# First version of a hand-synchronised, software-pipelined three-layer block: mixture-of-experts FFN, gated attention-like mixer, FFN again, over eight batches

A Trainium2 kernel in raw Bass, reviewed for correctness before it was run.

## The reference

~~~python
import numpy as np
import jax
import jax.numpy as jnp
def _softmax(x, axis=-1):
    return jax.nn.softmax(x, axis=axis)
def _gelu(x):
    return jax.nn.gelu(x, approximate=True)
def _silu(x):
    return jax.nn.silu(x)
def _sigmoid(x):
    return jax.nn.sigmoid(x)
def _layernorm(x, axis=-1, eps=1e-05):
    m = jnp.mean(x, axis=axis, keepdims=True)
    v = jnp.var(x, axis=axis, keepdims=True)
    return (x - m) / jnp.sqrt(v + eps)
def _scatter_add(tgt, idx, src, axis=0):
    return tgt.at[idx].add(src)
def _segment_sum(src, seg, n):
    return jax.ops.segment_sum(src, seg, n)
kernel_name = 'mk_macaron_d1_jaxref_r8_b4f904'
def setup_inputs(seed: int=0):
    np.random.seed(seed)
    _w = jnp.asarray
    def _L0_attn_setup():
        import jax, jax.numpy as jnp
        import numpy as np
        B_, T_, D_ = (8, 512, 128)
        def _reference_tuple_inner(u, WA, WB, WAf, WBf, w1, w2, b, Wc):
            bsz, seq_len, _ = u.shape
            xf = jnp.concatenate([u[:, :1], jnp.einsum('btd,ed->bte', u[:, 1:], WB)], axis=1)
            xb = jnp.concatenate([jnp.einsum('btd,ed->bte', u[:, 1:], WBf), u[:, -1:]], axis=1)
            gamma = jax.nn.sigmoid(xf @ w1.T + xb @ w2.T + b)
            y = gamma * (xf + xb) + (1.0 - gamma) * u
            final_output = jax.nn.sigmoid(y @ Wc.T).reshape(bsz, seq_len)
            return (y, gamma, final_output)
        key = jax.random.key(seed)
        ks = jax.random.split(key, 9)
        s = 1.0 / np.sqrt(D_)
        return {'u': jax.random.normal(ks[0], (B_, T_, D_), dtype=jnp.float32), 'WA': jax.random.uniform(ks[1], (D_, D_), jnp.float32, -s, s), 'WB': jax.random.uniform(ks[2], (D_, D_), jnp.float32, -s, s), 'WAf': jax.random.uniform(ks[3], (D_, D_), jnp.float32, -s, s), 'WBf': jax.random.uniform(ks[4], (D_, D_), jnp.float32, -s, s), 'w1': jax.random.uniform(ks[5], (1, D_), jnp.float32, -s, s), 'w2': jax.random.uniform(ks[6], (1, D_), jnp.float32, -s, s), 'b': jnp.zeros((1,), dtype=jnp.float32), 'Wc': jax.random.uniform(ks[7], (1, D_), jnp.float32, -s, s)}
    _L0_attn_in = _L0_attn_setup()
    def _L0_ffn_setup():
        import jax, jax.numpy as jnp
        import numpy as np
        TOP_K = 8
        key = jax.random.key(seed)
        ks = jax.random.split(key, 6)
        B, S, D, F, E = (2, 128, 128, 64, 64)
        x = jax.random.normal(ks[0], (B, S, D), dtype=jnp.float32)
        centroids = jax.random.normal(ks[1], (E, D), dtype=jnp.float32) * 0.05
        expert_biases = jnp.zeros((E,), dtype=jnp.float32)
        Ws_up = jax.random.normal(ks[2], (D, F), dtype=jnp.float32) / np.sqrt(D)
        Ws_down = jax.random.normal(ks[3], (F, D), dtype=jnp.float32) / np.sqrt(F)
        W_up = jax.random.normal(ks[4], (E, D, F), dtype=jnp.float32) / np.sqrt(D)
        W_down = jax.random.normal(ks[5], (E, F, D), dtype=jnp.float32) / np.sqrt(F)
        return {'x': x, 'centroids': centroids, 'expert_biases': expert_biases, 'Ws_up': Ws_up, 'Ws_down': Ws_down, 'W_up': W_up, 'W_down': W_down}
    _L0_ffn_in = _L0_ffn_setup()
    _d = {'L0_attn_u': _L0_attn_in['u'], 'L0_attn_WA': _L0_attn_in['WA'], 'L0_attn_WB': _L0_attn_in['WB'], 'L0_attn_WAf': _L0_attn_in['WAf'], 'L0_attn_WBf': _L0_attn_in['WBf'], 'L0_attn_w1': _L0_attn_in['w1'], 'L0_attn_w2': _L0_attn_in['w2'], 'L0_attn_b': _L0_attn_in['b'], 'L0_attn_Wc': _L0_attn_in['Wc'], 'L0_ffn_centroids': _L0_ffn_in['centroids'], 'L0_ffn_expert_biases': _L0_ffn_in['expert_biases'], 'L0_ffn_Ws_up': _L0_ffn_in['Ws_up'], 'L0_ffn_Ws_down': _L0_ffn_in['Ws_down'], 'L0_ffn_W_up': _L0_ffn_in['W_up'], 'L0_ffn_W_down': _L0_ffn_in['W_down']}
    _x0 = _d['L0_attn_u']
    _d['L0_attn_u'] = jax.random.normal(jax.random.fold_in(jax.random.key(seed), 1), (8, 512, 128), dtype=_x0.dtype)
    del _x0
    return _d
def reference(L0_attn_u, L0_attn_WA, L0_attn_WB, L0_attn_WAf, L0_attn_WBf, L0_attn_w1, L0_attn_w2, L0_attn_b, L0_attn_Wc, L0_ffn_centroids, L0_ffn_expert_biases, L0_ffn_Ws_up, L0_ffn_Ws_down, L0_ffn_W_up, L0_ffn_W_down):
    def _L0_attn_ref(u, WA, WB, WAf, WBf, w1, w2, b, Wc):
        import jax, jax.numpy as jnp
        import numpy as np
        B_, T_, D_ = (8, 512, 128)
        def _reference_tuple_inner(u, WA, WB, WAf, WBf, w1, w2, b, Wc):
            bsz, seq_len, _ = u.shape
            xf = jnp.concatenate([u[:, :1], jnp.einsum('btd,ed->bte', u[:, 1:], WB)], axis=1)
            xb = jnp.concatenate([jnp.einsum('btd,ed->bte', u[:, 1:], WBf), u[:, -1:]], axis=1)
            gamma = jax.nn.sigmoid(xf @ w1.T + xb @ w2.T + b)
            y = gamma * (xf + xb) + (1.0 - gamma) * u
            final_output = jax.nn.sigmoid(y @ Wc.T).reshape(bsz, seq_len)
            return (y, gamma, final_output)
        return _reference_tuple_inner(u, WA, WB, WAf, WBf, w1, w2, b, Wc)[0]
    def _L0_ffn_ref(x, centroids, expert_biases, Ws_up, Ws_down, W_up, W_down):
        import jax, jax.numpy as jnp
        import numpy as np
        TOP_K = 8
        B, S, D = x.shape
        E = centroids.shape[0]
        T = B * S
        xf = x.reshape(T, D)
        shared = jax.nn.silu(xf @ Ws_up) @ Ws_down
        aff = xf @ centroids.T
        biased = aff + expert_biases
        _, idx = jax.lax.top_k(biased, TOP_K)
        sel = jnp.take_along_axis(aff, idx, axis=1)
        w = jax.nn.sigmoid(sel)
        w = w / (jnp.sum(w, axis=-1, keepdims=True) + 1e-08)
        cw = jnp.zeros((T, E), dtype=x.dtype).at[jnp.arange(T)[:, None], idx].add(w)
        h = jax.nn.silu(jnp.einsum('td,edf->etf', xf, W_up))
        y = jnp.einsum('etf,efd->etd', h, W_down)
        routed = jnp.einsum('etd,te->td', y, cw)
        return (shared + routed).reshape(B, S, D)
    x = L0_attn_u
    x = x + 0.5 * _L0_ffn_ref(_layernorm(x, axis=-1), L0_ffn_centroids, L0_ffn_expert_biases, L0_ffn_Ws_up, L0_ffn_Ws_down, L0_ffn_W_up, L0_ffn_W_down)
    x = x + _L0_attn_ref(_layernorm(x, axis=-1), L0_attn_WA, L0_attn_WB, L0_attn_WAf, L0_attn_WBf, L0_attn_w1, L0_attn_w2, L0_attn_b, L0_attn_Wc)
    x = x + 0.5 * _L0_ffn_ref(_layernorm(x, axis=-1), L0_ffn_centroids, L0_ffn_expert_biases, L0_ffn_Ws_up, L0_ffn_Ws_down, L0_ffn_W_up, L0_ffn_W_down)
    return x
_drawn_inputs = setup_inputs
def setup_inputs(seed=0):
    import zlib
    import numpy as np
    out = dict(_drawn_inputs(seed))
    spreads = {'L0_ffn_expert_biases': (0.0, 0.1)}
    factors = {}
    for name, (base, spread) in spreads.items():
        noise = np.random.default_rng([zlib.crc32(name.encode()), seed]).standard_normal(out[name].shape)
        drawn = base * np.exp(spread * noise) if base else spread * noise
        out[name] = jnp.asarray(drawn.astype(out[name].dtype))
    for name, factor in factors.items():
        out[name] = (out[name] * factor).astype(out[name].dtype)
    return out
~~~

## The kernel

A first version; none has passed the check yet.

The kernel runs sixteen FFN phases back to back, interleaving the first FFN of one batch with the second FFN of another, so that TensorE always has expert tiles to work on. LayerNorm, routing, the mixer and the stores are slotted into the 34 tile steps of each phase by the `AT_*` tables. Products use an fp32r high/low split with three matmuls, and a four-deep PSUM ring carries up, silu, gate, split and down. Weight splitting is done in four pieces, with the down weights split during phase 0 so that the first phase can start early.

~~~python
from contextlib import ExitStack
import concourse.bass as bass
from concourse import mybir
B, T, D = 8, 512, 128
E, F, TOPK = 64, 64, 8
P = 128
NB = T // P
R = P // E
NJ = F // R
NSH = 2
NT = NJ + NSH
HT = T // (2 * NSH)
RING = 4
NHALF = NT // 2
AW = D + 2
AS = 256
NPIECE = 4
JP = NJ // NPIECE
LN_EPS = 1e-5
SUM_EPS = 1e-8
TAKEN = -3.0e38
class Phase:
    def __init__(self, p, q, at, prep=None, norm0=None, mid=None, norm2=None, keep=None, post=None, first=False):
        self.p, self.q, self.at, self.first = p, q, at, first
        self.prep, self.norm0, self.mid, self.norm2, self.keep, self.post = prep, norm0, mid, norm2, keep, post
PREP = ("x_t", "x_hi", "x_lo", "aff", "sig", "bias", "max", "take", "gate", "sum", "eps", "inv", "cw", "cw_t", "cw_copy")
MID = ("y_t", "x1", "u_stat", "u_aggr", "u_rstd", "u_norm", "xu", "u_t", "u_hi", "u_lo",
       "attn", "tanh", "gamma", "t1", "x2")
def slots(names, tiles):
    return dict(zip(names, tiles))
AT_FIRST = {
    **slots(("stat0", "aggr0", "rstd0", "norm0"), (1, 3, 4, 6)),
    **slots(PREP, (9, 10, 11, 14, 15, 16, 17, 18, 19, 20, 21, 22, 23, 26, 27)),
}
AT_MID_PREP = {
    "y": 4,
    **slots(MID, (6, 7, 8, 9, 9, 10, 11, 12, 13, 14, 15, 16, 16, 17, 17)),
    **slots(("stat2", "aggr2", "rstd2", "norm2"), (18, 19, 19, 20)),
    **slots(PREP, (22, 23, 23, 25, 26, 26, 27, 27, 28, 28, 29, 29, 29, 31, 32)),
}
AT_SECOND = {**AT_MID_PREP, "keep": 24, **slots(("stat0", "aggr0", "rstd0", "norm0"), (24, 25, 30, 32))}
AT_STEADY_A = {
    "y": 4, "aggr2": 0, "rstd2": 1, "norm2": 3, "y_t": 6, "out": 7,
    **slots(PREP, (8, 9, 10, 13, 14, 15, 16, 17, 18, 19, 20, 21, 21, 24, 25)),
    "keep": 11, **slots(("stat0", "aggr0", "rstd0", "norm0"), (23, 25, 26, 29)),
}
AT_STEADY_B = {
    "y": 4,
    **slots(PREP, (1, 2, 3, 6, 7, 8, 9, 10, 11, 12, 14, 15, 15, 18, 19)),
    **slots(MID, (12, 13, 14, 16, 17, 19, 20, 22, 23, 24, 27, 28, 28, 29, 31)),
    "stat2": 33,
}
AT_LAST = {"y": 4, "y_t": 6, "out": 7, "keep": 9}
def over_phases(eng, phase):
    phase(Phase(0, 0, AT_FIRST, norm0=1, prep=(0, 0, 1), first=True))
    phase(Phase(1, 1, AT_SECOND, mid=0, norm2=0, prep=(1, 2, 0), keep=0, norm0=2))
    phase(Phase(2, 0, AT_STEADY_B, prep=(1, 0, 2), mid=1))
    with eng.Fori(2, B - 1) as c:
        phase(Phase(2 * c - 1, 1, AT_STEADY_A, norm2=c - 1, post=c - 2, prep=(c, 2, c - 1), keep=c - 1, norm0=c + 1))
        phase(Phase(2 * c, 0, AT_STEADY_B, prep=(c, 0, c + 1), mid=c))
    c = B - 1
    at = {k: v for k, v in AT_STEADY_A.items() if k not in ("stat0", "aggr0", "rstd0", "norm0")}
    phase(Phase(2 * c - 1, 1, at, norm2=c - 1, post=c - 2, prep=(c, 2, c - 1), keep=c - 1))
    phase(Phase(2 * c, 0, AT_MID_PREP, mid=c, norm2=c, prep=(c, 2, c)))
    phase(Phase(2 * c + 1, 1, AT_LAST, post=c - 1, keep=c))
def build(nc, x, ident_in, cent_t, ebias, ws_up, ws_down, w_up, w_down, wb, wb_t, wbf, wbf_t, w1, w2, b_in, out):
    fp32, fp32r = mybir.dt.float32, mybir.dt.float32r
    ALU, ACT, AX = mybir.AluOpType, mybir.ActivationFunctionType, mybir.AxisListType
    ctx = ExitStack()
    with ctx:
        def sb(name, shape, dt=fp32):
            return ctx.enter_context(nc.sbuf_tensor(name, shape, dt))
        def sem(name):
            return ctx.enter_context(nc.semaphore(name))
        wu_raw, wd_raw = sb("wu_raw", [P, NJ, P]), sb("wd_raw", [P, NJ, P])
        wu_hi, wu_lo = sb("wu_hi", [P, NJ, P], fp32r), sb("wu_lo", [P, NJ, P], fp32r)
        wd_hi, wd_lo = sb("wd_hi", [P, NJ, P], fp32r), sb("wd_lo", [P, NJ, P], fp32r)
        SU, SDL, SDH = 0, 3 * F, 3 * F + D
        CE = SDH + D
        A1, A2 = CE + E, CE + E + AW
        I1, I2 = A2 + AW, A2 + 2 * AW
        SW = I2 + AW
        sm_raw = sb("sm_raw", [P, SW])
        sm_hi, sm_lo = sb("sm_hi", [P, SW], fp32r), sb("sm_lo", [P, SW], fp32r)
        wb_sb, wbf_sb = sb("wb_sb", [P, P]), sb("wbf_sb", [P, P])
        ident = sb("ident", [P, P])
        bias_b = sb("bias_b", [P, E])
        b_col, b_half = sb("b_col", [P, 1]), sb("b_half", [P, 1])
        neg_half = sb("neg_half", [P, NB])
        x_hi = [sb(f"x_hi{q}", [P, T], fp32r) for q in range(2)]
        x_lo = [sb(f"x_lo{q}", [P, T], fp32r) for q in range(2)]
        cw = [sb(f"cw{q}", [P, T]) for q in range(2)]
        gated = sb("gated", [P, RING, T])
        g_hi, g_lo = sb("g_hi", [P, RING, T], fp32r), sb("g_lo", [P, RING, T], fp32r)
        x_in, x_res = sb("x_in", [P, NB, D]), sb("x_res", [P, NB, D])
        x1, x2, x2_kept = sb("x1", [P, NB, D]), sb("x2", [P, NB, D]), sb("x2_kept", [P, NB, D])
        out_sb = sb("out_sb", [P, NB, D])
        normed = [sb(f"normed{k}", [P, NB, D]) for k in range(3)]
        xu, t1 = sb("xu", [P, NB, D]), sb("t1", [P, NB, D])
        y_sb = sb("y_sb", [P, T])
        stats = [sb(f"stats{k}", [P, NB, 6]) for k in range(3)]
        mv = [sb(f"mv{k}", [P, NB, 2]) for k in range(3)]
        var_eps = [sb(f"var_eps{k}", [P, NB]) for k in range(3)]
        rstd = [sb(f"rstd{k}", [P, NB]) for k in range(3)]
        th, gamma = sb("th", [P, NB]), sb("gamma", [P, NB])
        u_hi, u_lo = sb("u_hi", [P, T + 2], fp32r), sb("u_lo", [P, T + 2], fp32r)
        e0_hi, e0_lo = sb("e0_hi", [P, P], fp32r), sb("e0_lo", [P, P], fp32r)
        e1_hi, e1_lo = sb("e1_hi", [P, P], fp32r), sb("e1_lo", [P, P], fp32r)
        sig, biased, taken = sb("sig", [P, NB, E]), sb("biased", [P, NB, E]), sb("taken", [P, NB, E])
        top = sb("top", [P, NB, TOPK])
        w_sel, w_dup = sb("w_sel", [P, NB, E]), sb("w_dup", [P, NB, E, R])
        w_sum, w_eps, w_inv = sb("w_sum", [P, NB]), sb("w_eps", [P, NB]), sb("w_inv", [P, NB])
        up = [ctx.enter_context(nc.psum_tensor(f"up{i}", [P, T], fp32)) for i in range(RING)]
        y_ps = [ctx.enter_context(nc.psum_tensor(f"y{q}", [P, T], fp32)) for q in range(2)]
        side = ctx.enter_context(nc.psum_tensor("side", [P, 2 * T], fp32))
        side0, side1 = side[:, 0:T], side[:, T:2 * T]
        att = side[:, :].rearrange("p (n c) -> p n c", c=AS)
        side0_rows = side0.rearrange("p (n d) -> p n d", n=NB)
        small_in = [sem(f"small_in{i}") for i in range(3)]
        wu_in, wd_in = [sem(f"wu_in{i}") for i in range(NPIECE)], [sem(f"wd_in{i}") for i in range(NPIECE)]
        consts_set, v_done, sm_hi_done, sm_lo_done = (sem(s) for s in ("consts_set", "v_done", "sm_hi_done", "sm_lo_done"))
        v_copied, half_b_done = sem("v_copied"), sem("half_b_done")
        w_hi_done, w_lo_done = sem("w_hi_done"), sem("w_lo_done")
        up_done, silu_done, gate_done, hi_done = (sem(s) for s in ("up_done", "silu_done", "gate_done", "hi_done"))
        lo_done = [sem("lo_done_vector"), sem("lo_done_pool")]
        y_done, y_copied, y_turned = sem("y_done"), sem("y_copied"), sem("y_turned")
        x_in_done, x_res_done, out_stored = sem("x_in_done"), sem("x_res_done"), sem("out_stored")
        stat_done, mv_done = [sem(f"stat_done{k}") for k in range(3)], [sem(f"mv_done{k}") for k in range(3)]
        eps_done, rstd_done = [sem(f"eps_done{k}") for k in range(3)], [sem(f"rstd_done{k}") for k in range(3)]
        norm_done = [sem(f"norm_done{k}") for k in range(3)]
        def pair(name):
            return [sem(f"{name}{q}") for q in range(2)]
        x_turned, x_hi_done, x_lo_done, aff_done = pair("x_turned"), pair("x_hi_done"), pair("x_lo_done"), pair("aff_done")
        sig_done, bias_done, top_done, taken_done = pair("sig_done"), pair("bias_done"), pair("top_done"), pair("taken_done")
        sel_done, sum_done, sum_eps_done, inv_done = pair("sel_done"), pair("sum_done"), pair("sum_eps_done"), pair("inv_done")
        dup_done, cw_turned, cw_done = pair("dup_done"), pair("cw_turned"), pair("cw_done")
        x1_done, xu_done, u_turned, u_hi_done, u_lo_done = (sem(s) for s in ("x1_done", "xu_done", "u_turned", "u_hi_done", "u_lo_done"))
        att_done, tanh_done, gamma_done, t1_done = (sem(s) for s in ("att_done", "tanh_done", "gamma_done", "t1_done"))
        x2_done, kept_done, out_done = sem("x2_done"), sem("kept_done"), sem("out_done")
        norm_from = [x_in, x1, x2]
        norm_from_done = [None, x1_done, x2_done]
        def ring(q, t):
            return (NT * q + t) % RING
        def before(q, t):
            return (0, q, t) if t >= 0 else (1, 1 - q, t + NT)
        def width(t):
            return T if t < NJ else HT
        def rows(ap, n):
            return ap[:, n * P:(n + 1) * P]
        block = ctx.enter_context(nc.Block())
        @block.sync
        def _(sp):
            def rows_of(dram, c):
                return dram[bass.ds(c, 1), :, :].rearrange("o (n p) d -> p (o n) d", p=P)
            def load_x(c, wait=True):
                if wait:
                    sp.wait_ge(norm_done[0], c)
                sp.dma_start(x_in[:, :, :], rows_of(x, c)).then_inc(x_in_done, 16)
            def load_res(c, wait=True):
                if wait:
                    sp.wait_ge(x1_done, c)
                sp.dma_start(x_res[:, :, :], rows_of(x, c)).then_inc(x_res_done, 16)
            def store(c):
                sp.wait_ge(out_done, c + 1)
                sp.dma_start(rows_of(out, c), out_sb[:, :, :]).then_inc(out_stored, 16)
            load_x(0, wait=False)
            sp.dma_start(sm_raw[:, CE:CE + E], cent_t).then_inc(small_in[0], 16)
            sp.dma_start(ident[:, :], ident_in).then_inc(small_in[0], 16)
            sp.dma_start(bias_b[:, :], ebias.partition_broadcast(P)).then_inc(small_in[0], 16)
            for i in range(NPIECE):
                js = slice(i * JP, (i + 1) * JP)
                sp.dma_start(wu_raw[:, js, :], w_up[:, js, :]).then_inc(wu_in[i], 16)
            load_x(1)
            load_res(0, wait=False)
            load_x(2)
            load_res(1)
            with sp.Fori(2, B - 1) as c:
                load_x(c + 1)
                store(c - 2)
                load_res(c)
            store(B - 3)
            load_res(B - 1)
            store(B - 2)
            store(B - 1)
            sp.wait_ge(out_stored, 16 * B)
        @block.gpsimd
        def _(pool):
            def rstd_of(k, c):
                pool.wait_ge(mv_done[k], c + 1)
                nc.gpsimd.tensor_scalar_add(var_eps[k][:, :], mv[k][:, :, 1], LN_EPS).then_inc(eps_done[k], 1)
                pool.wait_ge(eps_done[k], c + 1)
                nc.gpsimd.tensor_tensor(rstd[k][:, :], var_eps[k][:, :], neg_half[:, :], ALU.pow).then_inc(rstd_done[k], 1)
            def spread(q, n):
                pool.wait_ge(inv_done[q], n + 1)
                nc.gpsimd.tensor_tensor(
                    w_dup[:, :, :, :], w_sel[:, :, :].unsqueeze(3).to_broadcast([P, NB, E, R]),
                    w_inv[:, :].unsqueeze(2).unsqueeze(3).to_broadcast([P, NB, E, R]), ALU.mult).then_inc(dup_done[q], 1)
            def low_part(ph, t):
                back, q, t = before(ph.q, t)
                i, w, n = ring(q, t), width(t), ph.p - back
                pool.wait_ge(hi_done, NT * n + t + 1)
                nc.gpsimd.tensor_tensor(g_lo[:, i, 0:w], gated[:, i, 0:w], g_hi[:, i, 0:w].bitcast(fp32),
                                        ALU.subtract).then_inc(lo_done[1], 1)
            def phase(ph):
                for t in range(NT):
                    if (t - 1) % 2 and not (ph.first and t == 0):
                        low_part(ph, t - 1)
                    for k, c in ((0, ph.norm0), (2, ph.norm2)):
                        if ph.at.get(f"rstd{k}") == t:
                            rstd_of(k, c)
                    if ph.at.get("u_rstd") == t:
                        rstd_of(1, ph.mid)
                    if ph.at.get("xu") == t:
                        pool.wait_ge(norm_done[1], ph.mid + 1)
                        nc.gpsimd.tensor_tensor(xu[:, :, :], x1[:, :, :], normed[1][:, :, :], ALU.add).then_inc(xu_done, 1)
                    if ph.at.get("gamma") == t:
                        pool.wait_ge(tanh_done, ph.mid + 1)
                        nc.gpsimd.tensor_scalar(gamma[:, :], th[:, :], 0.5, 0.5, ALU.mult, ALU.add).then_inc(gamma_done, 1)
                    if ph.at.get("keep") == t:
                        pool.wait_ge(x2_done, ph.keep + 1)
                        if ph.post is not None:
                            pool.wait_ge(out_done, ph.post + 1)
                        nc.gpsimd.tensor_copy(x2_kept[:, :, :], x2[:, :, :]).then_inc(kept_done, 1)
                    if ph.at.get("cw") == t:
                        spread(1 - ph.q, ph.prep[0])
            nc.gpsimd.memset(neg_half[:, :], -0.5).then_inc(consts_set, 1)
            pool.wait_ge(consts_set, 1)
            rstd_of(0, 0)
            spread(0, 0)
            over_phases(pool, phase)
            low_part(Phase(2 * B, 0, {}), -1)
        @block.scalar
        def _(act):
            def x_high(q, n):
                act.wait_ge(x_turned[q], n + 1)
                nc.scalar.copy(x_hi[q][:, :], side1).then_inc(x_hi_done[q], 1)
            def sigmoid(q, n):
                act.wait_ge(aff_done[q], n + 1)
                nc.scalar.activation(sig[:, :, :], side0[:, 0:NB * E].rearrange("p (n e) -> p n e", n=NB),
                                     ACT.Sigmoid).then_inc(sig_done[q], 1)
            def cw_copy(q, n):
                act.wait_ge(cw_turned[q], n + 1)
                nc.scalar.copy(cw[q][:, :], side1).then_inc(cw_done[q], 1)
            def silu(ph, t):
                q, i, w = ph.q, ring(ph.q, t), width(t)
                act.wait_ge(up_done, NT * ph.p + t + 1)
                dst = gated[:, i, 0:w] if t >= NJ and t % 2 else up[i][:, 0:w]
                nc.scalar.activation(dst, up[i][:, 0:w], ACT.Silu).then_inc(silu_done, 1)
            def high_part(ph, t):
                back, q, t = before(ph.q, t)
                i, w, n = ring(q, t), width(t), ph.p - back
                if t < NJ:
                    act.wait_ge(gate_done, NJ * n + t + 1)
                else:
                    act.wait_ge(silu_done, NT * n + t + 1)
                src = gated[:, i, 0:w] if t % 2 else up[i][:, 0:w]
                nc.scalar.copy(g_hi[:, i, 0:w], src).then_inc(hi_done, 1)
            def y_copy(p, q):
                act.wait_ge(y_done, p)
                act.wait_ge(y_turned, p - 1)
                nc.scalar.copy(y_sb[:, :], y_ps[q][:, :]).then_inc(y_copied, 1)
            def u_high(c):
                act.wait_ge(u_turned, c + 1)
                nc.scalar.copy(u_hi[:, 1:T], side1[:, 1:T])
                nc.scalar.copy(e0_hi[:, 0:1], side1[:, 0:1])
                nc.scalar.copy(e1_hi[:, P - 1:P], side1[:, T - 1:T]).then_inc(u_hi_done, 1)
            def phase(ph):
                for t in range(NT):
                    silu(ph, t)
                    if not (ph.first and t == 0):
                        high_part(ph, t - 1)
                    if ph.first and t % JP == 2 and t < NJ:
                        split_high(wd_hi, wd_raw, wd_in, t // JP)
                    if ph.at.get("y") == t:
                        y_copy(ph.p, 1 - ph.q)
                    if ph.at.get("x_hi") == t:
                        x_high(1 - ph.q, ph.prep[0])
                    if ph.at.get("sig") == t:
                        sigmoid(1 - ph.q, ph.prep[0])
                    if ph.at.get("cw_copy") == t:
                        cw_copy(1 - ph.q, ph.prep[0])
                    if ph.at.get("u_hi") == t:
                        u_high(ph.mid)
                    if ph.at.get("tanh") == t:
                        act.wait_ge(att_done, ph.mid + 1)
                        nc.scalar.activation(th[:, :].unsqueeze(2), att[:, :, D:D + 1], ACT.Tanh, bias=b_half[:, :],
                                             scale=0.5).then_inc(tanh_done, 1)
            def split_high(hi, raw, arrived, i):
                js = slice(i * JP, (i + 1) * JP)
                act.wait_ge(arrived[i], 16)
                nc.scalar.copy(hi[:, js, :], raw[:, js, :]).then_inc(w_hi_done, 1)
            act.dma_start(sm_raw[:, SU + F:SU + 2 * F], ws_up).then_inc(small_in[1], 16)
            act.dma_start(sm_raw[0:F, SDL:SDL + D], ws_down).then_inc(small_in[1], 16)
            act.dma_start(sm_raw[F:P, SDH:SDH + D], ws_down).then_inc(small_in[1], 16)
            act.dma_start(sm_raw[:, A1:A1 + D], wb_t).then_inc(small_in[1], 16)
            act.dma_start(sm_raw[:, A2:A2 + D], wbf_t).then_inc(small_in[1], 16)
            act.dma_start(sm_raw[:, I1:I1 + D], ident_in).then_inc(small_in[1], 16)
            act.dma_start(sm_raw[:, I2:I2 + D], ident_in).then_inc(small_in[1], 16)
            act.wait_ge(consts_set, 2)
            act.dma_start(sm_raw[:, I1 + D:I1 + D + 1], w1).then_inc(small_in[2], 16)
            act.dma_start(sm_raw[:, I2 + D:I2 + D + 1], w2).then_inc(small_in[2], 16)
            act.dma_start(wb_sb[:, :], wb).then_inc(small_in[2], 16)
            act.dma_start(wbf_sb[:, :], wbf).then_inc(small_in[2], 16)
            act.dma_start(b_col[:, :], b_in.partition_broadcast(P)).then_inc(small_in[2], 16)
            for i in range(NPIECE):
                js = slice(i * JP, (i + 1) * JP)
                act.dma_start(wd_raw[:, js, :], w_down[:, js, :]).then_inc(wd_in[i], 16)
            act.wait_ge(small_in[0], 48)
            nc.scalar.copy(sm_hi[:, CE:CE + E], sm_raw[:, CE:CE + E]).then_inc(sm_hi_done, 1)
            x_high(0, 0)
            sigmoid(0, 0)
            for i in range(NPIECE):
                split_high(wu_hi, wu_raw, wu_in, i)
            act.wait_ge(v_copied, 2)
            nc.scalar.copy(sm_hi[:, 0:CE], sm_raw[:, 0:CE])
            nc.scalar.copy(sm_hi[:, A1:SW], sm_raw[:, A1:SW]).then_inc(sm_hi_done, 1)
            cw_copy(0, 0)
            over_phases(act, phase)
            high_part(Phase(2 * B, 0, {}), -1)
            y_copy(2 * B, 1)
        @block.vector
        def _(dve):
            def stat(k, c):
                if k == 0:
                    dve.wait_ge(x_in_done, 16 * (c + 1))
                else:
                    dve.wait_ge(norm_from_done[k], c + 1)
                for n in range(NB):
                    last = nc.vector.bn_stats(stats[k][:, n, :], norm_from[k][:, n, :])
                last.then_inc(stat_done[k], 1)
            def aggr(k, c):
                dve.wait_ge(stat_done[k], c + 1)
                for n in range(NB):
                    last = nc.vector.bn_aggr(mv[k][:, n, :], stats[k][:, n, :])
                last.then_inc(mv_done[k], 1)
            def norm(k, c):
                dve.wait_ge(rstd_done[k], c + 1)
                for n in range(NB):
                    last = nc.vector.tensor_scalar(normed[k][:, n, :], norm_from[k][:, n, :], mv[k][:, n, 0:1],
                                                   rstd[k][:, n:n + 1], ALU.subtract, ALU.mult)
                last.then_inc(norm_done[k], 1)
            def x_low(q, n):
                dve.wait_ge(x_hi_done[q], n + 1)
                nc.vector.tensor_tensor(x_lo[q][:, :], side1, x_hi[q][:, :].bitcast(fp32), ALU.subtract).then_inc(x_lo_done[q], 1)
            def add_bias(q, n):
                dve.wait_ge(sig_done[q], n + 1)
                nc.vector.tensor_tensor(biased[:, :, :], side0[:, 0:NB * E].rearrange("p (n e) -> p n e", n=NB),
                                        bias_b[:, :].unsqueeze(1).to_broadcast([P, NB, E]), ALU.add).then_inc(bias_done[q], 1)
            def find_top(q, n):
                dve.wait_ge(bias_done[q], n + 1)
                for m in range(NB):
                    last = nc.vector.max(top[:, m, :], biased[:, m, :])
                last.then_inc(top_done[q], 1)
            def take_top(q, n):
                dve.wait_ge(top_done[q], n + 1)
                for m in range(NB):
                    last = nc.vector.match_replace(taken[:, m, :], top[:, m, :], biased[:, m, :], TAKEN)
                last.then_inc(taken_done[q], 1)
            def select(q, n):
                dve.wait_ge(taken_done[q], n + 1)
                nc.vector.scalar_tensor_tensor(w_sel[:, :, :], taken[:, :, :], TAKEN, sig[:, :, :],
                                               ALU.is_equal, ALU.mult).then_inc(sel_done[q], 1)
            def sum_up(q, n):
                dve.wait_ge(sel_done[q], n + 1)
                nc.vector.reduce_sum(w_sum[:, :], w_sel[:, :, :], axis=AX.X).then_inc(sum_done[q], 1)
            def add_eps(q, n):
                dve.wait_ge(sum_done[q], n + 1)
                nc.vector.tensor_scalar_add(w_eps[:, :], w_sum[:, :], SUM_EPS).then_inc(sum_eps_done[q], 1)
            def invert(q, n):
                dve.wait_ge(sum_eps_done[q], n + 1)
                nc.vector.reciprocal(w_inv[:, :], w_eps[:, :]).then_inc(inv_done[q], 1)
            def gate(ph, t):
                i = ring(ph.q, t)
                dve.wait_ge(silu_done, NT * ph.p + t + 1)
                nc.vector.tensor_tensor(gated[:, i, :] if t % 2 else up[i][:, :], up[i][:, :], cw[ph.q][:, :],
                                        ALU.mult).then_inc(gate_done, 1)
            def low_part(ph, t):
                back, q, t = before(ph.q, t)
                i, w, n = ring(q, t), width(t), ph.p - back
                dve.wait_ge(hi_done, NT * n + t + 1)
                nc.vector.tensor_tensor(g_lo[:, i, 0:w], up[i][:, 0:w], g_hi[:, i, 0:w].bitcast(fp32),
                                        ALU.subtract).then_inc(lo_done[0], 1)
            def split_low(lo, raw, hi, i, n):
                js = slice(i * JP, (i + 1) * JP)
                dve.wait_ge(w_hi_done, n)
                nc.vector.tensor_tensor(lo[:, js, :], raw[:, js, :], hi[:, js, :].bitcast(fp32),
                                        ALU.subtract).then_inc(w_lo_done, 1)
            def u_low(c):
                dve.wait_ge(u_hi_done, c + 1)
                for lo, hi, a, b, s in ((u_lo, u_hi, 1, T, 1), (e0_lo, e0_hi, 0, 1, 0), (e1_lo, e1_hi, P - 1, P, T - 1)):
                    last = nc.vector.tensor_tensor(lo[:, a:b], side1[:, s:s + b - a], hi[:, a:b].bitcast(fp32), ALU.subtract)
                last.then_inc(u_lo_done, 1)
            def last_sum(p, c):
                dve.wait_ge(y_turned, p)
                dve.wait_ge(kept_done, c + 1)
                dve.wait_ge(out_stored, 16 * c)
                nc.vector.scalar_tensor_tensor(out_sb[:, :, :], side0_rows, 0.5, x2_kept[:, :, :],
                                               ALU.mult, ALU.add).then_inc(out_done, 1)
            def phase(ph):
                q = 1 - ph.q
                n = ph.prep[0] if ph.prep else None
                for t in range(NT):
                    if t == 0:
                        use = ph.p // 2 if isinstance(ph.p, int) else (ph.p - ph.q) // 2
                        dve.wait_ge(cw_done[ph.q], use + 1)
                    if t < NJ:
                        gate(ph, t)
                    if t % 2 and not (ph.first and t == 0):
                        low_part(ph, t - 1)
                    if ph.first and t % JP == 3 and t < NJ:
                        split_low(wd_lo, wd_raw, wd_hi, t // JP, NPIECE + t // JP + 1)
                    for k, c in ((0, ph.norm0), (2, ph.norm2 if ph.norm2 is not None else ph.mid)):
                        if ph.at.get(f"stat{k}") == t:
                            stat(k, c)
                        if ph.at.get(f"aggr{k}") == t:
                            aggr(k, c)
                        if ph.at.get(f"norm{k}") == t:
                            norm(k, c)
                    for name, step in (("x_lo", x_low), ("bias", add_bias), ("max", find_top), ("take", take_top),
                                       ("gate", select), ("sum", sum_up), ("eps", add_eps), ("inv", invert)):
                        if ph.at.get(name) == t:
                            step(q, n)
                    if ph.at.get("x1") == t:
                        dve.wait_ge(y_turned, ph.p)
                        dve.wait_ge(x_res_done, 16 * (ph.mid + 1))
                        nc.vector.scalar_tensor_tensor(x1[:, :, :], side0_rows, 0.5, x_res[:, :, :],
                                                       ALU.mult, ALU.add).then_inc(x1_done, 1)
                    if ph.at.get("u_stat") == t:
                        stat(1, ph.mid)
                    if ph.at.get("u_aggr") == t:
                        aggr(1, ph.mid)
                    if ph.at.get("u_norm") == t:
                        norm(1, ph.mid)
                    if ph.at.get("u_lo") == t:
                        u_low(ph.mid)
                    if ph.at.get("t1") == t:
                        dve.wait_ge(tanh_done, ph.mid + 1)
                        nc.vector.tensor_tensor(t1[:, :, :], att[:, :, 0:D], normed[1][:, :, :],
                                                ALU.subtract).then_inc(t1_done, 1)
                    if ph.at.get("x2") == t:
                        dve.wait_ge(t1_done, ph.mid + 1)
                        dve.wait_ge(gamma_done, ph.mid + 1)
                        dve.wait_ge(xu_done, ph.mid + 1)
                        dve.wait_ge(kept_done, ph.mid)
                        for m in range(NB):
                            last = nc.vector.scalar_tensor_tensor(x2[:, m, :], t1[:, m, :], gamma[:, m:m + 1], xu[:, m, :],
                                                                  ALU.mult, ALU.add)
                        last.then_inc(x2_done, 1)
                    if ph.at.get("out") == t:
                        last_sum(ph.p, ph.post)
            nc.vector.memset(sm_raw[:, SU:SU + F], 0.0)
            nc.vector.memset(sm_raw[:, SU + 2 * F:SU + 3 * F], 0.0)
            nc.vector.memset(sm_raw[F:P, SDL:SDL + D], 0.0)
            nc.vector.memset(sm_raw[0:F, SDH:SDH + D], 0.0)
            nc.vector.memset(sm_raw[:, I1 + D:I1 + AW], 0.0)
            nc.vector.memset(sm_raw[:, I2 + D:I2 + AW], 0.0)
            for edge in (u_hi, u_lo):
                nc.vector.memset(edge[:, 0:1].bitcast(fp32), 0.0)
                nc.vector.memset(edge[:, T:T + 2].bitcast(fp32), 0.0)
            for edge in (e0_hi, e0_lo, e1_hi, e1_lo):
                last = nc.vector.memset(edge[:, :].bitcast(fp32), 0.0)
            last.then_inc(consts_set, 1)
            stat(0, 0)
            aggr(0, 0)
            norm(0, 0)
            dve.wait_ge(sm_hi_done, 1)
            nc.vector.tensor_tensor(sm_lo[:, CE:CE + E], sm_raw[:, CE:CE + E], sm_hi[:, CE:CE + E].bitcast(fp32),
                                    ALU.subtract).then_inc(sm_lo_done, 1)
            x_low(0, 0)
            add_bias(0, 0)
            find_top(0, 0)
            take_top(0, 0)
            select(0, 0)
            sum_up(0, 0)
            add_eps(0, 0)
            invert(0, 0)
            for i in range(NPIECE):
                split_low(wu_lo, wu_raw, wu_hi, i, i + 1)
            dve.wait_ge(small_in[2], 80)
            nc.vector.tensor_scalar_mul(b_half[:, :], b_col[:, :], 0.5).then_inc(half_b_done, 1)
            dve.wait_ge(v_done, 1)
            nc.vector.tensor_copy(sm_raw[:, A1 + D:A1 + AW], side0[:, 256:258]).then_inc(v_copied, 1)
            nc.vector.tensor_copy(sm_raw[:, A2 + D:A2 + AW], side0[:, 258:260]).then_inc(v_copied, 1)
            dve.wait_ge(sm_hi_done, 2)
            nc.vector.tensor_tensor(sm_lo[:, 0:CE], sm_raw[:, 0:CE], sm_hi[:, 0:CE].bitcast(fp32), ALU.subtract)
            nc.vector.tensor_tensor(sm_lo[:, A1:SW], sm_raw[:, A1:SW], sm_hi[:, A1:SW].bitcast(fp32),
                                    ALU.subtract).then_inc(sm_lo_done, 1)
            over_phases(dve, phase)
            last_sum(2 * B, B - 1)
        @block.tensor
        def _(pe):
            def split_product(o, a, b, start, stop):
                nc.tensor.matmul(o, a[0], b[0], start=start, stop=False)
                nc.tensor.matmul(o, a[0], b[1], start=False, stop=False)
                return nc.tensor.matmul(o, a[1], b[0], start=False, stop=stop)
            def small(a, b):
                return sm_hi[:, a:b], sm_lo[:, a:b]
            def turn(dst, src):
                for n in range(NB):
                    last = nc.tensor.transpose(rows(dst, n), src(n), ident[:, :])
                return last
            def turn_x(q, n, k, c):
                pe.wait_ge(norm_done[k], c + 1)
                turn(side1, lambda m: normed[k][:, m, :]).then_inc(x_turned[q], 1)
            def affinities(q, n):
                pe.wait_ge(x_lo_done[q], n + 1)
                for m in range(NB):
                    last = split_product(side0[:, m * E:(m + 1) * E], (rows(x_hi[q], m), rows(x_lo[q], m)),
                                         small(CE, CE + E), True, True)
                last.then_inc(aff_done[q], 1)
            def turn_cw(q, n):
                pe.wait_ge(dup_done[q], n + 1)
                turn(side1, lambda m: w_dup[:, m, :, :].rearrange("p e r -> p (e r)")).then_inc(cw_turned[q], 1)
            def turn_y(p):
                pe.wait_ge(y_copied, p)
                turn(side0, lambda m: rows(y_sb, m)).then_inc(y_turned, 1)
            def attention(c):
                pe.wait_ge(u_lo_done, c + 1)
                for m in range(NB):
                    o, a = att[:, m, 0:AW], m * P
                    edge = m in (0, NB - 1)
                    split_product(o, (u_hi[:, a:a + P], u_lo[:, a:a + P]), small(A1, A1 + AW), True, False)
                    last = split_product(o, (u_hi[:, a + 1:a + 1 + P], u_lo[:, a + 1:a + 1 + P]),
                                         small(A2, A2 + AW), False, not edge)
                    if m == 0:
                        last = split_product(o, (e0_hi[:, :], e0_lo[:, :]), small(I1, I1 + AW), False, True)
                    if m == NB - 1:
                        last = split_product(o, (e1_hi[:, :], e1_lo[:, :]), small(I2, I2 + AW), False, True)
                last.then_inc(att_done, 1)
            def up_product(ph, t):
                q, o = ph.q, up[ring(ph.q, t)]
                if t < NJ:
                    last = split_product(o[:, :], (wu_hi[:, t, :], wu_lo[:, t, :]), (x_hi[q][:, :], x_lo[q][:, :]), True, True)
                else:
                    for h in range(2):
                        s = SU + F * (1 - h)
                        a = ((t - NJ) * 2 + h) * HT
                        last = split_product(o[:, 0:HT], small(s, s + P), (x_hi[q][:, a:a + HT], x_lo[q][:, a:a + HT]), h == 0, h == 1)
                last.then_inc(up_done, 1)
            def down_product(ph, t):
                back, q, t = before(ph.q, t)
                i, w, n = ring(q, t), width(t), ph.p - back
                pe.wait_ge(lo_done[t % 2], NHALF * n + t // 2 + 1)
                g = (g_hi[:, i, 0:w], g_lo[:, i, 0:w])
                if t < NJ:
                    split_product(y_ps[q][:, :], (wd_hi[:, t, :], wd_lo[:, t, :]), g, t == 0, False)
                    return
                for h in range(2):
                    s, a = (SDL, SDH)[h], ((t - NJ) * 2 + h) * HT
                    last = split_product(y_ps[q][:, a:a + HT], small(s, s + D), g, False, t == NT - 1 and h == 1)
                if t == NT - 1:
                    last.then_inc(y_done, 1)
            def phase(ph):
                q = 1 - ph.q
                for t in range(NT):
                    if not (ph.first and t < RING):
                        down_product(ph, t - RING)
                    if ph.first and t < NJ and t % JP == 0:
                        pe.wait_ge(w_lo_done, t // JP + 1)
                    if ph.first and t < NJ and t % JP == RING - 1:
                        pe.wait_ge(w_lo_done, NPIECE + t // JP + 1)
                    if t == 0:
                        use = ph.p // 2 if isinstance(ph.p, int) else (ph.p - ph.q) // 2
                        pe.wait_ge(x_lo_done[ph.q], use + 1)
                    up_product(ph, t)
                    if ph.at.get("x_t") == t:
                        if ph.mid is None or ph.norm2 is None:
                            prev = ph.prep[0] if ph.q else ph.prep[0]
                            pe.wait_ge(cw_done[ph.q], (prev if ph.q else prev) + (0 if ph.q else 1))
                        turn_x(q, *ph.prep)
                    if ph.at.get("aff") == t:
                        if ph.post is not None:
                            pe.wait_ge(out_done, ph.post + 1)
                        affinities(q, ph.prep[0])
                    if ph.at.get("y_t") == t:
                        if ph.mid is not None and ph.norm2 is None:
                            pe.wait_ge(bias_done[q], ph.prep[0] + 1)
                        turn_y(ph.p)
                    if ph.at.get("cw_t") == t:
                        turn_cw(q, ph.prep[0])
                    if ph.at.get("u_t") == t:
                        if ph.norm2 is None:
                            pe.wait_ge(cw_done[q], ph.prep[0] + 1)
                        else:
                            pe.wait_ge(cw_done[ph.q], ph.p // 2 + 1)
                        pe.wait_ge(norm_done[1], ph.mid + 1)
                        turn(side1, lambda m: normed[1][:, m, :]).then_inc(u_turned, 1)
                    if ph.at.get("attn") == t:
                        attention(ph.mid)
            pe.wait_ge(small_in[0], 48)
            turn_x(0, 0, 0, 0)
            pe.wait_ge(sm_lo_done, 1)
            affinities(0, 0)
            pe.wait_ge(small_in[2], 80)
            pe.wait_ge(bias_done[0], 1)
            nc.tensor.matmul(side0[:, 256:258], wb_sb[:, :], sm_raw[:, I1 + D:I1 + AW], start=True, stop=True)
            nc.tensor.matmul(side0[:, 258:260], wbf_sb[:, :], sm_raw[:, I2 + D:I2 + AW], start=True, stop=True).then_inc(v_done, 1)
            turn_cw(0, 0)
            pe.wait_ge(sm_lo_done, 2)
            over_phases(pe, phase)
            for t in range(NT, NT + RING):
                down_product(Phase(2 * B - 1, 1, {}), t - RING)
            pe.wait_ge(out_done, B - 1)
            turn_y(2 * B)
def kernel(L0_attn_u, L0_attn_WA, L0_attn_WB, L0_attn_WAf, L0_attn_WBf, L0_attn_w1, L0_attn_w2, L0_attn_b, L0_attn_Wc,
           L0_ffn_centroids, L0_ffn_expert_biases, L0_ffn_Ws_up, L0_ffn_Ws_down, L0_ffn_W_up, L0_ffn_W_down):
    import numpy as np
    import concourse.bacc as bacc
    from concourse.bass_utils import run_bass_kernel_spmd
    def lay(a):
        return np.ascontiguousarray(a)
    WB, WBf = np.asarray(L0_attn_WB), np.asarray(L0_attn_WBf)
    w_up = np.asarray(L0_ffn_W_up).reshape(E, D, NJ, R).transpose(1, 2, 0, 3).reshape(D, NJ, P)
    w_down = np.asarray(L0_ffn_W_down).reshape(E, NJ, R, D).transpose(0, 2, 1, 3).reshape(P, NJ, D)
    arrays = {
        "x": lay(L0_attn_u), "ident": np.eye(P, dtype=np.float32), "cent_t": lay(np.asarray(L0_ffn_centroids).T),
        "ebias": lay(L0_ffn_expert_biases), "ws_up": lay(L0_ffn_Ws_up), "ws_down": lay(L0_ffn_Ws_down),
        "w_up": lay(w_up), "w_down": lay(w_down), "wb": lay(WB), "wb_t": lay(WB.T), "wbf": lay(WBf), "wbf_t": lay(WBf.T),
        "w1": lay(np.asarray(L0_attn_w1).reshape(D, 1)), "w2": lay(np.asarray(L0_attn_w2).reshape(D, 1)),
        "b": lay(L0_attn_b),
    }
    nc = bacc.Bacc("TRN2", target_bir_lowering=False, num_devices=1)
    args = [nc.dram_tensor(f"in_{k}", a.shape, mybir.dt.from_np(a.dtype), kind="ExternalInput").ap() for k, a in arrays.items()]
    out = nc.dram_tensor("out_0", (B, T, D), mybir.dt.float32, kind="ExternalOutput").ap()
    build(nc, *args, out)
    r = run_bass_kernel_spmd(nc, [{f"in_{k}": a for k, a in arrays.items()}], core_ids=[0])
    return r.results[0]["out_0"]
~~~

## The check

The check is the build for the chip, then a run in the instruction-level simulator with its race detector on. The run must end, and the outputs must be finite and agree with the reference within bounds. The ways it can end:

A. it passes
B. a data race: two accesses to the same memory (SBUF, PSUM or DRAM) that nothing orders, a PSUM bank conflict among them
C. a semaphore race: a wait that different increments can meet, or an increment or clear that is not ordered with a wait and can change what the wait sees
D. deadlock or hang: instructions wait on each other for ever, whether the build finds the cycle, the simulator stops, or the run times out
E. NaN or inf turns up in an output or on the way
F. wrong values: finite, but they differ from the reference by more than the check allows
G. a read of memory that was never written or still holds another tile's data, or an access out of bounds
H. the build refuses the kernel: no space, an operand or instruction that the hardware rules do not allow, or a check of the builder such as low-precision accumulation
I. the chip stops the program with an error

## The review, before the run

**Start-up of phase 0 (least trust).** `w_lo_done` is incremented only by `split_low` on VectorE. The prologue adds 4, for the `wu` pieces. The fifth comes from phase 0, step 3, under `if ph.first and t % JP == 3 and t < NJ`, with JP = 8.

In that VectorE step, `gate(ph, t)` stands first and waits `silu_done >= 4`. That is ScalarE's `silu(3)`, which waits `up_done >= 4`, and that increment is the end of `up_product(ph, 3)`.

On TensorE at t = 3, `if ph.first and t < NJ and t % JP == RING - 1` is true. It waits `w_lo_done >= NPIECE + 0 + 1 = 5`, and this stands before `up_product(ph, t)`.

So TensorE waits for the fifth split, VectorE for `silu(3)`, and ScalarE for `up(3)`, which TensorE has not issued. `w_lo_done` stays at 4, `up_done` at 3 and `silu_done` at 3. No other line increments any of them, so this cycle closes whatever the timing. The wait belongs after `up(3)`, or the split belongs at step 2 or before the gate.

**Input loads.** Seven ScalarE DMAs increment `small_in[1]`, and no engine waits on it. `nc.scalar.copy(sm_hi[:, 0:CE], ...)` and the A1:SW copy read those bytes after only `v_copied >= 2`, which descends from `small_in[2] >= 80`. The Trainium skill (DMA: Bandwidth & Descriptors) says completion is not FIFO per issuing engine, so a later load that runs on fewer SDMA engines proves nothing about an earlier one's other engines. This may be a real race. Whether it is reported depends on whether the detector orders a queue's DMAs among themselves. It lies in the prologue, before the stuck step.

**`consts_set`.** GpSimd and VectorE each add 1 without ordering, and `pool.wait_ge(consts_set, 1)` means GpSimd's own `neg_half` memset. VectorE's increment could meet that wait. ScalarE's wait for 2 is sound. This is a second early candidate for a report.

**Ring.** `up(t)` follows `down(t-4)`, which waits `lo_done[t % 2]`. That covers silu, gate, high and low of the old tile. `ring(1,30) = ring(0,0) = 0` and `ring(0,30) = ring(1,0) = 2`, so the phase edge lines up. `gated`, `g_hi` and `g_lo` are protected by the same chain. Even tiles are lowered by VectorE and odd ones by GpSimd, 17 each per phase, matching `NHALF`.

**Side banks in the prologue.** ScalarE and VectorE reads are serial through `sig_done`/`bias_done` and `x_hi_done`/`x_lo_done`. The two small products wait for `bias_done[0]`. TensorE's next writes to side0 follow `sm_lo_done >= 2`, which follows the copies out.

**DMA reuse.** `load_x(c)` waits `norm_done[0] >= c`, and `load_res(c)` waits `x1_done >= c`. `last_sum` waits `out_stored >= 16*c` before overwriting `out_sb`. Each of these semaphores has one transfer in flight.

**Counts over the loop.** Phases run 0, 1, 2, then 3 to 12, then 13, 14, 15. Each parity receives eight preparations, n = 0 to 7. `stat2` in phase 2c uses `mid = c`, and `aggr2` in phase 2c+1 uses the same batch. The tails supply `high_part`, the last low part, `y_copy` and `turn_y`.

**Layouts and space.** The `w_up`/`w_down` layouts agree on f = 2j + r. The shifted zero-padded `ws_up` windows put two token groups on the two row halves. Column 0 and the tail of `u_hi`/`u_lo` are zero, and `e0`/`e1` restore the two edge tokens. PSUM uses exactly 8 banks, and SBUF about 180 KiB per partition.

**Numerics.** Three split products keep routing close to fp32. `0.5*tanh(0.5z) + 0.5` equals sigmoid. The fp32 memsets through `bitcast` onto fp32r tensors are a small build risk.

The deadlock needs no assumption about the detector. The two prologue faults precede it only if the detector sees them and stops at once.

Chances: A 1%, B 21%, C 15%, D 55%, E 1%, F 1%, G 1%, H 4%, I 1%.

Forecast: D

## The result

The version failed with a semaphore race.

~~~text
SemaphoreRace: DVE (I-2097) increments semaphore 111:consts_set from 1 to 2 and is not ordered after Pool (I-111)'s wait for it >= 1, which can be met by Pool (I-109) (incremented it to 1) and also by this update: on hardware the wait may pass after either.
~~~

## The repair

A later version passed the same check. Against the failing version:

~~~diff
--- before.py
+++ after.py
@@ -137,6 +137,7 @@
         x1_done, xu_done, u_turned, u_hi_done, u_lo_done = (sem(s) for s in ("x1_done", "xu_done", "u_turned", "u_hi_done", "u_lo_done"))
         att_done, tanh_done, gamma_done, t1_done = (sem(s) for s in ("att_done", "tanh_done", "gamma_done", "t1_done"))
         x2_done, kept_done, out_done = sem("x2_done"), sem("kept_done"), sem("out_done")
+        held, power_set = sem("held"), sem("power_set")
         norm_from = [x_in, x1, x2]
         norm_from_done = [None, x1_done, x2_done]
         def ring(q, t):
@@ -145,6 +146,9 @@
             return (0, q, t) if t >= 0 else (1, 1 - q, t + NT)
         def width(t):
             return T if t < NJ else HT
+        def hold(eng, s, value):
+            eng.wait_ge(s, value)
+            eng.sem_inc(held, 1)
         def rows(ap, n):
             return ap[:, n * P:(n + 1) * P]
         block = ctx.enter_context(nc.Block())
@@ -186,7 +190,7 @@
         @block.gpsimd
         def _(pool):
             def rstd_of(k, c):
-                pool.wait_ge(mv_done[k], c + 1)
+                hold(pool, mv_done[k], c + 1)
                 nc.gpsimd.tensor_scalar_add(var_eps[k][:, :], mv[k][:, :, 1], LN_EPS).then_inc(eps_done[k], 1)
                 pool.wait_ge(eps_done[k], c + 1)
                 nc.gpsimd.tensor_tensor(rstd[k][:, :], var_eps[k][:, :], neg_half[:, :], ALU.pow).then_inc(rstd_done[k], 1)
@@ -214,17 +218,17 @@
                         pool.wait_ge(norm_done[1], ph.mid + 1)
                         nc.gpsimd.tensor_tensor(xu[:, :, :], x1[:, :, :], normed[1][:, :, :], ALU.add).then_inc(xu_done, 1)
                     if ph.at.get("gamma") == t:
-                        pool.wait_ge(tanh_done, ph.mid + 1)
+                        hold(pool, tanh_done, ph.mid + 1)
                         nc.gpsimd.tensor_scalar(gamma[:, :], th[:, :], 0.5, 0.5, ALU.mult, ALU.add).then_inc(gamma_done, 1)
                     if ph.at.get("keep") == t:
-                        pool.wait_ge(x2_done, ph.keep + 1)
                         if ph.post is not None:
                             pool.wait_ge(out_done, ph.post + 1)
+                        hold(pool, x2_done, ph.keep + 1)
                         nc.gpsimd.tensor_copy(x2_kept[:, :, :], x2[:, :, :]).then_inc(kept_done, 1)
                     if ph.at.get("cw") == t:
                         spread(1 - ph.q, ph.prep[0])
-            nc.gpsimd.memset(neg_half[:, :], -0.5).then_inc(consts_set, 1)
-            pool.wait_ge(consts_set, 1)
+            nc.gpsimd.memset(neg_half[:, :], -0.5).then_inc(power_set, 1)
+            pool.wait_ge(power_set, 1)
             rstd_of(0, 0)
             spread(0, 0)
             over_phases(pool, phase)
@@ -296,7 +300,7 @@
             act.dma_start(sm_raw[:, A2:A2 + D], wbf_t).then_inc(small_in[1], 16)
             act.dma_start(sm_raw[:, I1:I1 + D], ident_in).then_inc(small_in[1], 16)
             act.dma_start(sm_raw[:, I2:I2 + D], ident_in).then_inc(small_in[1], 16)
-            act.wait_ge(consts_set, 2)
+            act.wait_ge(consts_set, 1)
             act.dma_start(sm_raw[:, I1 + D:I1 + D + 1], w1).then_inc(small_in[2], 16)
             act.dma_start(sm_raw[:, I2 + D:I2 + D + 1], w2).then_inc(small_in[2], 16)
             act.dma_start(wb_sb[:, :], wb).then_inc(small_in[2], 16)
@@ -329,7 +333,7 @@
                     last = nc.vector.bn_stats(stats[k][:, n, :], norm_from[k][:, n, :])
                 last.then_inc(stat_done[k], 1)
             def aggr(k, c):
-                dve.wait_ge(stat_done[k], c + 1)
+                hold(dve, stat_done[k], c + 1)
                 for n in range(NB):
                     last = nc.vector.bn_aggr(mv[k][:, n, :], stats[k][:, n, :])
                 last.then_inc(mv_done[k], 1)
@@ -347,12 +351,12 @@
                 nc.vector.tensor_tensor(biased[:, :, :], side0[:, 0:NB * E].rearrange("p (n e) -> p n e", n=NB),
                                         bias_b[:, :].unsqueeze(1).to_broadcast([P, NB, E]), ALU.add).then_inc(bias_done[q], 1)
             def find_top(q, n):
-                dve.wait_ge(bias_done[q], n + 1)
+                hold(dve, bias_done[q], n + 1)
                 for m in range(NB):
                     last = nc.vector.max(top[:, m, :], biased[:, m, :])
                 last.then_inc(top_done[q], 1)
             def take_top(q, n):
-                dve.wait_ge(top_done[q], n + 1)
+                hold(dve, top_done[q], n + 1)
                 for m in range(NB):
                     last = nc.vector.match_replace(taken[:, m, :], top[:, m, :], biased[:, m, :], TAKEN)
                 last.then_inc(taken_done[q], 1)
@@ -553,12 +557,12 @@
             def phase(ph):
                 q = 1 - ph.q
                 for t in range(NT):
+                    if ph.first and t % JP == RING and t < NJ:
+                        pe.wait_ge(w_lo_done, NPIECE + t // JP + 1)
                     if not (ph.first and t < RING):
                         down_product(ph, t - RING)
                     if ph.first and t < NJ and t % JP == 0:
                         pe.wait_ge(w_lo_done, t // JP + 1)
-                    if ph.first and t < NJ and t % JP == RING - 1:
-                        pe.wait_ge(w_lo_done, NPIECE + t // JP + 1)
                     if t == 0:
                         use = ph.p // 2 if isinstance(ph.p, int) else (ph.p - ph.q) // 2
                         pe.wait_ge(x_lo_done[ph.q], use + 1)
~~~

## Which parts matter

Each of these was run through the same check:

- only the part of the repair at lines 140 to 140 (from `norm_from = [x_in, x1, x2]`) of the failing version: failed with a semaphore race, as before
- only the part of the repair at lines 556 to 561 (from `if not (ph.first and t < RING):`) of the failing version: failed with a semaphore race, as before
- the repair without its part at lines 217 to 227 (from `pool.wait_ge(tanh_done, ph.mid + 1)`) of the failing version: failed with a semaphore race ("SemaphoreRace: Pool (I-112) waits for semaphore $111 consts_set >= 1, which can be met by Pool (I-109) (incremented it to 1) and also by DVE (I-2109) (incremented it to 2): on hardware the wait may pass after either.")
- the repair without its part at lines 299 to 332 (from `act.wait_ge(consts_set, 2)`) of the failing version: deadlocked ("DeadlockException: Deadlock detected! / simulate(): machine quiescent with 11 timeline(s) still parked — deadlock: /   core 0 I-117: parked on SemWait { wait: SyncWait { sync_type: semaphore, id: 168, ant_name: Some("inv_done0"), wait_mode: sem_ge_imm, wait_value: Some(1), wait_reg: None }, receive_overhead_ns: 35 }")
- the repair without its part at lines 350 to 355 (from `dve.wait_ge(bias_done[q], n + 1)`) of the failing version: passed the check
- the repair without its part at lines 556 to 561 (from `if not (ph.first and t < RING):`) of the failing version: deadlocked ("DeadlockException: Deadlock detected! / simulate(): machine quiescent with 56 timeline(s) still parked — deadlock: /   core 0 I-121: parked on SemWait { wait: SyncWait { sync_type: semaphore, id: 122, ant_name: Some("hi_done"), wait_mode: sem_ge_imm, wait_value: Some(4), wait_reg: None }, receive_overhead_ns: 35 }")

## Why

**The fault.** Two engines increment one semaphore, and one of them also waits for a value that either increment can supply. GpSimd's prologue has `nc.gpsimd.memset(neg_half[:, :], -0.5).then_inc(consts_set, 1)` and then `pool.wait_ge(consts_set, 1)`. VectorE's prologue ends its memsets with `last.then_inc(consts_set, 1)`. No other line increments `consts_set`.

VectorE's stream begins with those memsets and has no wait before the increment, so nothing orders it against GpSimd's wait. In the simulated run the Pool memset (I-109) took the count to 1 and VectorE (I-2097) took it from 1 to 2. With the other order, VectorE's increment would have met the wait. The wait is meant to prove that `neg_half` is written, and it then proves only that one of two writers has finished. `act.wait_ge(consts_set, 2)` needs both increments and is not ambiguous.

**What removes it.** GpSimd's memset and wait move to `power_set`. `consts_set` keeps VectorE's increment alone, so ScalarE's wait becomes `act.wait_ge(consts_set, 1)`. Each wait now has exactly one increment that can meet it, so this is a cure and does not merely silence the check.

The runs agree:
- Without lines 217 to 227, the race on `consts_set` returns.
- Without lines 299 to 332, ScalarE still waits for 2 while only one increment exists. It stops before `x_high(0, 0)`, VectorE never reaches `invert(0, 0)`, and GpSimd's `spread(0, 0)` parks on `inv_done0` >= 1, as the message shows.
- The new semaphore names alone (line 140) change nothing.

**A second fault behind it.** Take phase 0, step 3.
- TensorE's wait `pe.wait_ge(w_lo_done, NPIECE + t // JP + 1)` asks for 5 and stands before `up_product(ph, t)`.
- VectorE's `gate(ph, t)` stands before the `split_low` that makes the fifth increment, and waits for `silu_done` 4.
- ScalarE's `silu(ph, t)` waits for `up_done` 4, which `up_product` for tile 3 supplies.

So TensorE waits for VectorE, VectorE for ScalarE and ScalarE for TensorE. The repair asks for the same value at step 4, before `down_product` of tile 0, after tile 3's up product has been issued.

Without lines 556 to 561 the repaired kernel deadlocks. Its waiter on `hi_done` >= 4 is GpSimd's `low_part` for tile 3, the only code that waits for that value. Those lines alone leave the semaphore race as before, so they are needed to pass but do not touch the first message.

**The rest.** The `hold` calls add an increment of `held`, which nothing waits on. Those in `find_top` and `take_top` are not needed: the repair without lines 350 to 355 passed. The `hold` calls in `aggr` and for `gamma` and `keep`, and the reordered `keep` waits, share hunks with needed lines and were not run apart. The one in `rstd_of` was not run apart either. What `hold` is for is not settled.

A smaller repair that answers the two traced faults is `power_set`, ScalarE's wait for 1 and the moved `w_lo_done` wait; it was not run.

The repaired version still never waits on `small_in[1]`, and it passed. Whether that omission harms a chip is not settled by these runs.

## On a chip

On a chip the wait can pass before the `neg_half` memset has finished. A stale read still looks unlikely: the Trainium skill (GPSIMD Engine Reference) has each core finish its share of one Pool instruction before starting the next, and the `pow` also waits on `eps_done` from an add that follows the memset on the same partitions. This rests on that page and the code; no run shows it.

## The review in hindsight

The review named the cause and chose another letter. It wrote "VectorE's increment could meet that wait", which is the case that letter C describes, "a wait that different increments can meet", and gave C 15%.

The step that went wrong is the weight given to "The two prologue faults precede it only if the detector sees them and stops at once." The condition is sound, but the check's description already states that the race detector is on and lists this kind of race; it does not say that the detector stops at once. The review had noted that both faults come early and still put the later deadlock first. Both increments and GpSimd's wait stand in the prologues, ahead of `over_phases`, while the deadlock needs phase 0, step 3. Two unordered increments of 1 against a wait for 1 need no timing argument, and in the run this earlier fault was the one reported.

The deadlock it traced is real: the repair without lines 556 to 561 deadlocks, with GpSimd parked on `hi_done` >= 4, as that cycle predicts. It was second in line.

It said that the missing wait on `small_in[1]` may be a real race. The repaired version passed without one, so this check does not report it, and no run shows what a chip would do.

## What to carry to other kernels

For each semaphore, list every increment with its engine and every waited value. If increments from two engines are unordered, a wait for less than their total can be met by the wrong one, so give each producer its own semaphore. When such a semaphore is split, recount every other wait on it: leaving ScalarE's wait at 2 turned this race into a deadlock. When several faults are found, rank them by where they stand in the streams, because a check that stops at its first report may never reach the later ones; here the prologue race was reported and the deadlock in phase 0 was not.
